# A change to a kernel

A Trainium2 kernel in Tile for eight cores. Each change is traced through the code before it is run; then its result is given, and at the end why.

## The inputs

From the reference program:

~~~python
kernel_name = 'mk_prb_d1_jaxref_r4_1b7da6'
~~~

The reference program's inputs, by name, type and shape, before any split over the cores:

~~~text
L0_attn_hidden_states: bfloat16 [1, 2048, 1024]
L0_attn_in_proj_w: bfloat16 [10304, 1024]
L0_attn_conv_weight: bfloat16 [6144, 4]
L0_attn_conv_bias: bfloat16 [6144]
L0_attn_dt_bias: bfloat16 [64]
L0_attn_A_log: bfloat16 [64]
L0_attn_D: bfloat16 [64]
L0_attn_norm_weight: bfloat16 [4096]
L0_attn_out_proj_w: bfloat16 [1024, 4096]
L0_ffn_W_base: bfloat16 [1024, 1024]
L0_ffn_b_base: bfloat16 [1024]
L0_ffn_W_router: bfloat16 [8, 1024]
L0_ffn_A: bfloat16 [8, 16, 1024]
L0_ffn_B: bfloat16 [8, 1024, 16]
~~~

## The kernel

This version passes the check below. Lines that stand in the diff are not repeated here, as marked.

~~~python
import concourse.bass as bass
import concourse.tile as tile
from concourse import mybir
from concourse.masks import make_identity
BF = mybir.dt.bfloat16
F32 = mybir.dt.float32
ALU = mybir.AluOpType
ACT = mybir.ActivationFunctionType
ALL = ("core_a", "core_b", "hbm")
RG = [list(range(8))]
L = 2048
DM = 1024
W = 512
NW = L // W
T = W // 8
Q = 128
NQ = W // Q
# ... lines 18 to 32 stand in the diff
    nc = tc.nc
    V, S, P, PE, SP = nc.vector, nc.scalar, nc.gpsimd, nc.tensor, nc.sync
    hs = ins["L0_attn_hidden_states"]
    in_w = ins["L0_attn_in_proj_w"]
    cw, cb = ins["L0_attn_conv_weight"], ins["L0_attn_conv_bias"]
    out = outs[0]
# ... lines 39 to 50 stand in the diff
        ident = const.tile([128, 128], BF, name="ident")
        make_identity(nc, ident[:])
        identf = const.tile([128, 128], F32, name="identf")
        make_identity(nc, identf[:])
        tri = const.tile([128, 128], F32, name="tri")
# ... lines 56 to 73 stand in the diff
            inc = cc.remote_dma_broadcast_einops(out, in_, remote_sem=sem, **pattern)
            cc.wait_inc(sem, inc, acquire=[out])
        sstack = ExitStack()
        st = sstack.enter_context(tc.sbuf_pool(name="st", bufs=1))
        xr = []
        for q in range(2):
            t = st.tile([128, DM], BF, name=f"xr{q}")
            for j in range(2):
# ... lines 82 to 89 stand in the diff
            SP.dma_start(out=t[:], in_=in_w[bass.ds(base, 128), :])
            raw[c] = t
        row_base = {c: pid * 512 + (4096 + c * 128) for c in range(4)}
        row_base[4] = pid * 128 + 8192
# ... lines 94 to 107 stand in the diff
        SP.dma_start(out=cwb[:, 0:4, :], in_=cw[bass.ds(pid * 512, 512), :].rearrange("(a p) k -> p a k", p=128))
        SP.dma_start(out=cwb[:, 4, :], in_=cw[bass.ds(pid * 128 + 4096, 128), :])
        SP.dma_start(out=cwb[:, 5, :], in_=cw[bass.ds(pid * 128 + 5120, 128), :])
# ... lines 111 to 146 stand in the diff
            for j in range(2):
                V.bn_stats(stats[:, j, :], xr[q][:, 512 * j:512 * j + 512])
# ... lines 149 to 162 stand in the diff
        def gather_xn(w):
            exchange(xn[w][:], mine[w // 2][:, w % 2], repeat="R p k f -> S p R k f")
        gather_xn(0)
        gather_xn(1)
        win = {}
        flip = [0]
        def evac(dst, src):
            flip[0] += 1
            if flip[0] % 3:
                V.tensor_copy(out=dst, in_=src)
            else:
                S.activation(dst, src, ACT.Copy)
        def transpose_rows(src_of, n, name):
            tp = bank(name, "acc", BF, [128, KT, 128], bufs=2)
# ... lines 177 to 231 stand in the diff
            V.tensor_scalar(out=nm[:], in0=m8[:, 0:1], scalar1=-1.0, scalar2=None, op0=ALU.mult)
            ex = st.tile([128, 9], F32, name="ex", bufs=2)
            S.activation(ex[:, 0:8], lg[:], ACT.Exp, bias=nm[:])
            S.activation(ex[:, 8:9], m8[:, 1:2], ACT.Exp, bias=nm[:])
            den = st.tile([128, 1], F32, name="den", bufs=2)
            V.tensor_scalar(out=den[:], in0=ex[:, 8:9], scalar1=1.0, scalar2=0.5, op0=ALU.add, op1=ALU.mult)
            V.reciprocal(den[:], den[:])
            wt = st.tile([128, 8], F32, name="wt", bufs=2)
            V.scalar_tensor_tensor(out=wt[:], in0=lg[:], scalar=m8[:, 1:2], in1=ex[:, 0:8], op0=ALU.is_ge, op1=ALU.mult)
            V.tensor_scalar(out=wt[:], in0=wt[:], scalar1=den[:], scalar2=None, op0=ALU.mult)
            hw = st.tile([128, 8, 16], BF, name="hw", bufs=2)
            V.tensor_tensor(out=hw[:], in0=hp[:, 0:128].rearrange("p (e r) -> p e r", e=8),
# ... lines 244 to 298 stand in the diff
            S.activation(pr[:, 3, :], acc[:], ACT.Identity, scale=cwf[:, c, 3:4])
            P.tensor_copy(out=carry[:, c, :], in_=h[:, W:W + 3])
            for k in range(3):
                V.tensor_scalar(out=pr[:, k, :], in0=h[:, k:k + W], scalar1=cwf[:, c, k:k + 1], scalar2=None,
                                op0=ALU.mult)
            V.tensor_tensor(out=pr[:, 0:2, :], in0=pr[:, 0:2, :], in1=pr[:, 2:4, :], op=ALU.add)
            V.tensor_tensor(out=conv_out[w][:, c, :], in0=pr[:, 0, :], in1=pr[:, 1, :], op=ALU.add)
# ... lines 306 to 364 stand in the diff
            tp = bank("tps", "tr", BF, [128, 5, 128])
            for c in range(5):
# ... lines 367 to 402 stand in the diff
                    h = 2 * p4 + hh
                    PE.matmul(yp[64 * hh:64 * hh + 64, p4, :], xdt[:, h, :], M[:, h, :], start=True, stop=first)
                if not first:
                    for hh in range(2):
                        h = 2 * p4 + hh
                        PE.matmul(yp[64 * hh:64 * hh + 64, p4, :], state["bf"][:, h, :], ce[:, h, :],
                                  start=False, stop=True)
            if not last:
                sp = bank("sp", "S", F32, [128, 8, 64])
                PE.matmul(sp[:].rearrange("p a b -> p (a b)"), bt[:], xw[:].rearrange("p a b -> p (a b)"),
                          start=True, stop=True)
                if first:
                    sn = state["f"] = wb2.tile([128, 8, 64], F32, name="sn", bufs=1)
                    V.tensor_copy(out=sn[:], in_=sp[:])
                else:
                    sn = state["f"]
                    P.tensor_tensor(out=sn[:], in0=sn[:], in1=eb[:, :, Q - 1:Q].to_broadcast([128, 8, 64]), op=ALU.mult)
                    V.tensor_tensor(out=sn[:], in0=sn[:], in1=sp[:], op=ALU.add)
# ... lines 421 to 502 stand in the diff
~~~

## The check

Each version is built for the chip and then run in the instruction-level simulator with its race detector on. The run must end, and the outputs must be finite and agree with the reference within bounds. A version can fail by a data race, a semaphore race, a deadlock, NaN or inf, wrong values, a read of memory that it has not written, or a refusal by the build. The simulator fills memory that was never written with NaN and refuses most reads of bytes that still belong to an earlier tile. Tile gives a tile its slot at its first write; tiles of one tag take their slots in the order in which the code first writes them, while other ready work may be reordered; a deadlock over slots is found when the kernel is built.

## Change 1, to the kernel above

~~~diff
--- before.py
+++ after.py
@@ -18,15 +18,17 @@
 KT = DM // 128
 NT = 6
 EPS = 1e-5
-NSEM = 4 + 1 + 4 + 4 + 4
+PIECES = [(0, 0, 4), (1, 0, 4), (2, 0, 4), (3, 0, 2), (3, 2, 1), (3, 3, 1)]
+NSEM = NW + 2 + 2 * len(PIECES)
+EXPS, SILU = "natural_log_exp_and_others", "silu_and_others"
 def input_shard_spec():
     return {
-        "L0_attn_dt_bias": (ALL,),
         "L0_attn_A_log": (ALL,),
         "L0_attn_D": (ALL,),
         "L0_attn_norm_weight": (ALL,),
         "L0_attn_out_proj_w": (None, ALL),
-        "L0_ffn_W_base": (None, ALL),
+        "L0_ffn_W_base": (ALL, None),
+        "L0_ffn_b_base": (ALL,),
         "L0_ffn_B": (None, ALL, None),
     }
 def kernel(tc, ins, outs):
@@ -39,12 +41,16 @@
     pid = SP.partition_id()
     from contextlib import ExitStack
     with ExitStack() as es:
-        es.enter_context(nc.allow_low_precision("bf16 intermediates")) if hasattr(nc, "allow_low_precision") else None
         const = es.enter_context(tc.sbuf_pool(name="const", bufs=1))
         keep = es.enter_context(tc.sbuf_pool(name="keep", bufs=1))
         xn = [keep.tile([128, 8, KT, T], BF, name=f"xn{w}") for w in range(NW)]
-        wo = keep.tile([128, 8, 4, DM], BF, name="wo")
-        recv = [keep.tile([128, 8, 4, T], BF, name=f"recv{w}") for w in range(NW)]
+        recv = [keep.tile([128, 8, NQ, 128], BF, name=f"recv{w}") for w in range(2)]
+        g0 = keep.tile([128, 8, KT, T], BF, name="g0")
+        hwt_all = keep.tile([128, 8, NW, T], BF, name="hwt_all")
+        rdt = keep.tile([128, 8, 2, 8], F32, name="rdt")
+        wo = keep.tile([128, 4, DM], BF, name="wo")
+        wbt = keep.tile([128, KT + 1, 128], BF, name="wbt")
+        resb = keep.tile([128, NW * NQ, 128], BF, name="resb")
         ps = es.enter_context(tc.psum_pool(name="ps", bufs=1))
         def bank(name, tag, dtype=F32, shape=None, bufs=1):
             return ps.tile(shape or [128, 512], dtype, name=name, tag=tag, bufs=bufs)
@@ -56,18 +62,16 @@
         P.memset(tri[:], 1.0)
         P.affine_select(out=tri[:], in_=tri[:], compare_op=ALU.is_ge, fill=0.0, base=0,
                         pattern=[[1, 128]], channel_multiplier=-1)
-        ones = const.tile([128, 128], BF, name="ones")
-        P.memset(ones[:], 1.0 / 512.0)
-        epst = const.tile([128, 1], F32, name="epst")
-        V.memset(epst[:], EPS)
+        one = const.tile([128, 1], BF, name="one")
+        P.memset(one[:], 1.0)
         onet = const.tile([128, 1], F32, name="onet")
         V.memset(onet[:], 1.0)
-        wstack = ExitStack()
-        wbp = wstack.enter_context(tc.sbuf_pool(name="wbp", bufs=1, side="right"))
-        wb = wbp.tile([128, 8, DM + 128], BF, name="wb")
+        mhalf = const.tile([128, 1], F32, name="mhalf")
+        V.memset(mhalf[:], -0.5)
+        wa = es.enter_context(tc.sbuf_pool(name="wa", bufs=2))
         cc = es.enter_context(tc.collective(
             replica_groups=RG, sems=NSEM,
-            shared_outs=[t[:] for t in (*xn, *recv, wo, wb)]))
+            shared_outs=[t[:] for t in (*xn, *recv, g0, hwt_all, rdt)]))
         free_sems = list(cc.sems)
         def exchange(out, in_, **pattern):
             sem = free_sems.pop(0)
@@ -82,8 +86,15 @@
                 SP.dma_start(out=t[64 * j:64 * j + 64, :],
                              in_=hs[0, bass.ds(pid * T + (2 * q + j) * W, T), :])
             xr.append(t)
-        wdt_raw = st.tile([8, DM], BF, name="wdt_raw")
-        SP.dma_start(out=wdt_raw[:], in_=in_w[bass.ds(pid * 8 + 10240, 8), :])
+        dtr_raw = st.tile([72, DM], BF, name="dtr_raw")
+        S.dma_start(out=dtr_raw[0:64, :], in_=in_w[10240:10304, :])
+        S.dma_start(out=dtr_raw[64:72, :], in_=ins["L0_ffn_W_router"][:, :])
+        a_raw = st.tile([128, DM], BF, name="a_raw")
+        S.dma_start(out=a_raw[:], in_=ins["L0_ffn_A"][:, :, :].rearrange("e r d -> (e r) d"))
+        dtb = const.tile([128, 64], BF, name="dtb")
+        S.dma_start(out=dtb[:], in_=ins["L0_attn_dt_bias"][:].partition_broadcast(128))
+        alog = const.tile([128, 8], BF, name="alog")
+        S.dma_start(out=alog[:], in_=ins["L0_attn_A_log"][:].partition_broadcast(128))
         raw = {}
         def load_rows(c, base):
             t = st.tile([128, DM], BF, name=f"raw{c}", tag="raw", bufs=5)
@@ -94,14 +105,7 @@
         row_base[5] = pid * 128 + 9216
         for c in range(4):
             row_base[6 + c] = pid * 512 + c * 128
-        order = [4, 5, 0, 1, 2, 3, 6, 7, 8, 9]
-        for c in order[:2]:
-            load_rows(c, row_base[c])
-        dtb = const.tile([128, 8], BF, name="dtb")
-        SP.dma_start(out=dtb[:], in_=ins["L0_attn_dt_bias"][:].partition_broadcast(128))
-        alog = const.tile([128, 8], BF, name="alog")
-        SP.dma_start(out=alog[:], in_=ins["L0_attn_A_log"][:].partition_broadcast(128))
-        for c in order[2:6]:
+        for c in (4, 5, 0, 1, 2, 3):
             load_rows(c, row_base[c])
         cwb = const.tile([128, NT, 4], BF, name="cwb")
         cbb = const.tile([128, NT], BF, name="cbb")
@@ -111,36 +115,23 @@
         SP.dma_start(out=cbb[:, 0:4], in_=cb[bass.ds(pid * 512, 512)].rearrange("(a p) -> p a", p=128))
         SP.dma_start(out=cbb[:, 4:5], in_=cb[bass.ds(pid * 128 + 4096, 128)].rearrange("(a p) -> p a", p=128))
         SP.dma_start(out=cbb[:, 5:6], in_=cb[bass.ds(pid * 128 + 5120, 128)].rearrange("(a p) -> p a", p=128))
-        for c in order[6:]:
+        for c in (6, 7, 8, 9):
             load_rows(c, row_base[c])
-        wb_raw = st.tile([128, KT, 128], BF, name="wb_raw")
-        SP.dma_start(out=wb_raw[:], in_=ins["L0_ffn_W_base"][:, :].rearrange("(a p) i -> p a i", p=128))
+        wb_raw = st.tile([128, DM], BF, name="wb_raw")
+        SP.dma_start(out=wb_raw[:], in_=ins["L0_ffn_W_base"][:, :])
         bm_raw = st.tile([128, 8, 16], BF, name="bm_raw")
         SP.dma_start(out=bm_raw[:], in_=ins["L0_ffn_B"][:, :, :].rearrange("e o r -> o e r"))
-        a_raw = st.tile([128, DM], BF, name="a_raw")
-        SP.dma_start(out=a_raw[:], in_=ins["L0_ffn_A"][:, :, :].rearrange("e r d -> (e r) d"))
-        r_raw = st.tile([8, DM], BF, name="r_raw")
-        SP.dma_start(out=r_raw[:], in_=ins["L0_ffn_W_router"][:, :])
-        wo_raw = []
-        for i in range(4):
-            t = st.tile([128, KT, 128], BF, name=f"wo_raw{i}", tag="raw", bufs=5)
-            SP.dma_start(out=t[:], in_=ins["L0_attn_out_proj_w"][:, 128 * i:128 * i + 128].rearrange("(a p) i -> p a i", p=128))
-            wo_raw.append(t)
+        wo_raw = st.tile([128, KT, 512], BF, name="wo_raw")
+        SP.dma_start(out=wo_raw[:], in_=ins["L0_attn_out_proj_w"][:, :].rearrange("(a p) i -> p a i", p=128))
         nwb = const.tile([128, 4], BF, name="nwb")
         SP.dma_start(out=nwb[:], in_=ins["L0_attn_norm_weight"][:].rearrange("(a p) -> p a", p=128))
         dsb = const.tile([128, 4], BF, name="dsb")
         for h in range(2):
             SP.dma_start(out=dsb[64 * h:64 * h + 64, :],
                          in_=ins["L0_attn_D"][:].rearrange("(j two) -> two j", two=2)[h, :].partition_broadcast(64))
-        bias = wbp.tile([128, 512], BF, name="bias")
-        for h in range(2):
-            SP.dma_start(out=bias[64 * h:64 * h + 64, :],
-                         in_=ins["L0_ffn_b_base"][512 * h:512 * h + 512].partition_broadcast(64))
-        xres = wbp.tile([128, NW, 512], BF, name="xres")
-        for w in range(NW):
-            for h in range(2):
-                SP.dma_start(out=xres[64 * h:64 * h + 64, w, :],
-                             in_=hs[0, bass.ds(pid * T + w * W, T), 512 * h:512 * h + 512])
+        bias = st.tile([128, 128], BF, name="bias")
+        SP.dma_start(out=bias[:], in_=ins["L0_ffn_b_base"][:].partition_broadcast(128))
+        SP.dma_start(out=resb[:], in_=hs[0, :, bass.ds(pid * 128, 128)].rearrange("(a p) c -> p a c", p=128))
         mine = []
         for q in range(2):
             stats = st.tile([128, 2, 6], F32, name="stats", bufs=2)
@@ -149,14 +140,14 @@
             mv = st.tile([128, 2], F32, name="mv", bufs=2)
             V.bn_aggr(mv[:], stats[:].rearrange("p a b -> p (a b)"))
             rs = st.tile([128, 1], F32, name="rs", bufs=2)
-            S.activation(rs[:], mv[:, 1:2], ACT.Ln, bias=epst[:])
-            S.activation(rs[:], rs[:], ACT.Exp, scale=-0.5)
+            V.tensor_scalar(out=rs[:], in0=mv[:, 1:2], scalar1=EPS, scalar2=None, op0=ALU.add)
+            P.tensor_tensor(out=rs[:], in0=rs[:], in1=mhalf[:], op=ALU.pow)
             xq = xr[q]
             V.tensor_scalar(out=xq[:], in0=xr[q][:], scalar1=mv[:, 0:1], scalar2=rs[:], op0=ALU.subtract, op1=ALU.mult)
             tp = bank("tpx", "tr", BF, [128, KT, 2, T])
             for k in range(KT):
                 PE.transpose(tp[:, k, :, :].rearrange("p a b -> p (a b)"), xq[:, 128 * k:128 * k + 128], ident[:])
-            m = wbp.tile([128, 2, KT, T], BF, name=f"mine{q}")
+            m = st.tile([128, 2, KT, T], BF, name=f"mine{q}")
             V.tensor_copy(out=m[:, 0], in_=tp[:, :, 0, :])
             S.activation(m[:, 1], tp[:, :, 1, :], ACT.Copy)
             mine.append(m)
@@ -177,55 +168,46 @@
             for k in range(KT):
                 PE.transpose(tp[:, k, :n], src_of(k), ident[:n, :n])
             return tp
-        wdt = keep.tile([128, KT, 8], BF, name="wdt")
-        tp = transpose_rows(lambda k: wdt_raw[:, 128 * k:128 * k + 128], 8, "tpd")
-        V.tensor_copy(out=wdt[:], in_=tp[:, :, 0:8])
-        for c in order:
+        def make_win(c):
             tp = transpose_rows(lambda k: raw[c][:, 128 * k:128 * k + 128], 128, "tpw")
             win[c] = keep.tile([128, KT, 128], BF, name=f"win{c}")
             evac(win[c][:], tp[:])
-        wbs = st.tile([128, DM + 128], BF, name="wbs")
-        tp = transpose_rows(lambda k: wb_raw[:, k, :], 128, "tpb")
-        evac(wbs[:, 0:DM], tp[:].rearrange("p k a -> p (k a)"))
-        tp = bank("tpm", "acc", BF, [128, KT, 128], bufs=2)
-        PE.transpose(tp[:, 0, :], bm_raw[:].rearrange("p e r -> p (e r)"), ident[:])
-        evac(wbs[:, DM:DM + 128], tp[:, 0, :])
-        exchange(wb[:], wbs[:], repeat="R p f -> S p R f")
-        gather_xn(2)
-        gather_xn(3)
-        nw = const.tile([128, 4], F32, name="nw")
-        V.tensor_copy(out=nw[:], in_=nwb[:])
-        wos = st.tile([128, 4, DM], BF, name="wos")
-        for i in range(4):
-            tp = transpose_rows(lambda k: wo_raw[i][:, k, :], 128, "tpo")
-            V.tensor_scalar(out=wos[:, i, :], in0=tp[:].rearrange("p k a -> p (k a)"), scalar1=nw[:, i:i + 1],
-                            scalar2=None, op0=ALU.mult)
-            exchange(wo[:, :, i, :], wos[:, i, :], repeat="R p f -> S p R f")
+        art = st.tile([128, KT, 200], BF, name="art")
+        tp = transpose_rows(lambda k: dtr_raw[:, 128 * k:128 * k + 128], 72, "tpd")
+        V.tensor_copy(out=art[:, :, 128:200], in_=tp[:, :, 0:72])
+        tp = transpose_rows(lambda k: a_raw[:, 128 * k:128 * k + 128], 128, "tpa")
+        evac(art[:, :, 0:128], tp[:])
+        make_win(4)
+        make_win(5)
+        dtbf = const.tile([128, 64], F32, name="dtbf")
+        V.tensor_copy(out=dtbf[:], in_=dtb[:])
         av = const.tile([128, 8], F32, name="av")
         S.activation(av[:], alog[:], ACT.Exp)
         V.tensor_scalar(out=av[:], in0=av[:], scalar1=-1.0, scalar2=None, op0=ALU.mult)
-        cwf = const.tile([128, NT, 4], F32, name="cwf")
-        V.tensor_copy(out=cwf[:], in_=cwb[:])
-        cbf = const.tile([128, NT], F32, name="cbf")
-        V.tensor_copy(out=cbf[:], in_=cbb[:])
-        dsf = const.tile([128, 4], F32, name="dsf")
-        V.tensor_copy(out=dsf[:], in_=dsb[:])
-        dtbf = const.tile([128, 8], F32, name="dtbf")
-        V.tensor_copy(out=dtbf[:], in_=dtb[:])
-        art = st.tile([128, KT, 136], BF, name="art")
-        tp = transpose_rows(lambda k: a_raw[:, 128 * k:128 * k + 128], 128, "tpa")
-        evac(art[:, :, 0:128], tp[:])
-        tp = transpose_rows(lambda k: r_raw[:, 128 * k:128 * k + 128], 8, "tpr")
-        V.tensor_copy(out=art[:, :, 128:136], in_=tp[:, :, 0:8])
-        hwt = []
+        sdt = st.tile([128, 8, 2, 8], F32, name="sdt")
+        hps = []
         for q in range(2):
-            hp = bank("hp", "misc", F32, [128, 136])
+            hp = bank("hp", "out", F32, [128, 200], bufs=2)
             for k in range(KT):
                 for j in range(2):
                     PE.matmul(hp[64 * j:64 * j + 64, :], mine[q][:, j, k, :], art[:, k, :],
                               start=(k == 0), stop=(k == KT - 1))
+            hps.append(hp)
+            z = st.tile([128, 64], F32, name="z", bufs=2)
+            V.tensor_tensor(out=z[:], in0=hp[:, 128:192], in1=dtbf[:], op=ALU.add)
+            e = st.tile([128, 64], F32, name="ze", bufs=2)
+            V.tensor_scalar(out=e[:], in0=z[:], scalar1=-1.0, scalar2=None, op0=ALU.mult)
+            V.tensor_tensor(out=e[:], in0=e[:], in1=z[:], op=ALU.min)
+            S.activation(e[:], e[:], ACT.Exp)
+            S.activation(e[:], e[:], ACT.Ln, bias=onet[:])
+            V.scalar_tensor_tensor(out=sdt[:, :, q, :], in0=z[:].rearrange("p (s h) -> p s h", s=8), scalar=0.0,
+                                   in1=e[:].rearrange("p (s h) -> p s h", s=8), op0=ALU.max, op1=ALU.add)
+        exchange(rdt[:], sdt[:], rearrange="R p S q h -> S p R q h")
+        hwt = st.tile([128, NW, T], BF, name="hwt")
+        for q in range(2):
+            hp = hps[q]
             lg = st.tile([128, 8], F32, name="lg", bufs=2)
-            V.tensor_copy(out=lg[:], in_=hp[:, 128:136])
+            V.tensor_copy(out=lg[:], in_=hp[:, 192:200])
             m8 = st.tile([128, 8], F32, name="m8", bufs=2)
             V.max(out=m8[:], in_=lg[:])
             nm = st.tile([128, 1], F32, name="nm", bufs=2)
@@ -244,55 +226,70 @@
                             in1=wt[:].unsqueeze(2).to_broadcast([128, 8, 16]), op=ALU.mult)
             tp = bank("tph", "tr", BF, [128, 128])
             PE.transpose(tp[:], hw[:].rearrange("p e r -> p (e r)"), ident[:])
-            t = wbp.tile([128, 2, T], BF, name=f"hwt{q}")
-            V.tensor_copy(out=t[:].rearrange("p a b -> p (a b)"), in_=tp[:])
-            hwt.append(t)
-        sstack.close()
-        wa = es.enter_context(tc.sbuf_pool(name="wa", bufs=2, reuse_waits="tile"))
-        EXPS, SILU = "natural_log_exp_and_others", "silu_and_others"
+            V.tensor_copy(out=hwt[:, 2 * q:2 * q + 2, :].rearrange("p a b -> p (a b)"), in_=tp[:])
+        gather_xn(2)
+        exchange(hwt_all[:], hwt[:], repeat="R p w f -> S p R w f")
+        gather_xn(3)
+        for c in (0, 1, 2, 3):
+            make_win(c)
+        da = const.tile([128, 8, 2, 8], F32, name="da")
+        V.tensor_tensor(out=da[:], in0=rdt[:], in1=av[:].unsqueeze(1).unsqueeze(1).to_broadcast([128, 8, 2, 8]),
+                        op=ALU.mult)
+        ident2 = const.tile([128, 2, 128], F32, name="ident2")
+        tri2 = const.tile([128, 2, 128], F32, name="tri2")
+        P.memset(ident2[:], 1.0)
+        P.memset(tri2[:], 1.0)
+        for b in range(2):
+            for r in range(2):
+                pp = slice(64 * b, 64 * b + 64)
+                for t, ops in ((tri2, (1,)), (ident2, (1, -1))):
+                    for sgn in ops:
+                        P.affine_select(out=t[pp, r, :], in_=t[pp, r, :], compare_op=ALU.is_ge, fill=0.0,
+                                        base=-sgn * 64 * r, pattern=[[sgn, 128]], channel_multiplier=-sgn)
+        def whole(src, mat, name, dst):
+            pt = bank(name, "misc", F32, [128, 2, NQ, 16])
+            for b in range(2):
+                pp = slice(64 * b, 64 * b + 64)
+                view = src[pp].rearrange("p (j r) q h -> p r j (q h)", r=2)
+                for r in range(2):
+                    PE.matmul(pt[:, b], mat[pp, r, :], view[:, r], start=(r == 0), stop=(r == 1))
+            V.tensor_copy(out=dst[:], in_=pt[:])
+        dtc = const.tile([128, 2, NQ, 16], F32, name="dtc")
+        cum = const.tile([128, 2, NQ, 16], F32, name="cum")
+        whole(da, tri2, "cp", cum)
+        whole(rdt, ident2, "dtp", dtc)
+        ct = bank("ct", "misc", F32, [128, 128])
+        PE.transpose(ct[:], cum[:].rearrange("p a b c -> p (a b c)"), identf[:])
+        cts = st.tile([128, 128], F32, name="cts")
+        V.tensor_copy(out=cts[:], in_=ct[:])
+        dram = es.enter_context(tc.tile_pool(name="dram", bufs=1, space=bass.MemoryType.DRAM))
+        dr = dram.tile([128, 128], F32, name="dr")
+        SP.dma_start(out=dr[:], in_=cts[:])
+        def heads(t, w, j):
+            return t[:, w % 2, j, 8 * (w // 2):8 * (w // 2) + 8]
+        cwf = const.tile([128, NT, 4], F32, name="cwf")
+        V.tensor_copy(out=cwf[:], in_=cwb[:])
+        cbf = const.tile([128, NT], F32, name="cbf")
+        V.tensor_copy(out=cbf[:], in_=cbb[:])
+        dsf = const.tile([128, 4], F32, name="dsf")
+        V.tensor_copy(out=dsf[:], in_=dsb[:])
+        nw = const.tile([128, 4], F32, name="nw")
+        V.tensor_copy(out=nw[:], in_=nwb[:])
         carry = const.tile([128, NT, 3], BF, name="carry")
         P.memset(carry[:], 0.0)
-        dram = es.enter_context(tc.tile_pool(name="dram", bufs=2, space=bass.MemoryType.DRAM))
-        conv_out, pend, gates, scal = {}, {}, {}, {}
+        manual = es.enter_context(tc.manual_schedule(engines={mybir.EngineType.Activation}))
+        conv_out, gates = {}, {}
+        es_eb, es_E = {}, {}
         def proj(w, c):
             acc = bank("acc", "acc", bufs=2)
             for k in range(KT):
                 PE.matmul(acc[:], win[c][:, k, :], xn[w][:, :, k, :], start=(k == 0), stop=(k == KT - 1))
             return acc
-        def do_dt(w):
-            dp = bank("dp", "misc", F32, [128, NQ, 8])
-            for j in range(NQ):
-                for k in range(KT):
-                    for r in range(2):
-                        PE.matmul(dp[64 * r:64 * r + 64, j, :], xn[w][:, 2 * j + r, k, :], wdt[:, k, :],
-                                  start=(k == 0), stop=(k == KT - 1))
-            z = wa.tile([128, NQ, 8], F32, name="z")
-            V.tensor_tensor(out=z[:], in0=dp[:], in1=dtbf[:].unsqueeze(1).to_broadcast([128, NQ, 8]), op=ALU.add)
-            e = wa.tile([128, NQ, 8], F32, name="ze")
-            S.activation(e[:], z[:], ACT.Abs)
-            S.activation(e[:], e[:], ACT.Exp, scale=-1.0)
-            S.activation(e[:], e[:], ACT.Ln, bias=onet[:])
-            dt = wa.tile([128, NQ, 8], F32, name="dt")
-            V.scalar_tensor_tensor(out=dt[:], in0=z[:], scalar=0.0, in1=e[:], op0=ALU.max, op1=ALU.add)
-            da = wa.tile([128, NQ, 8], F32, name="da")
-            V.tensor_tensor(out=da[:], in0=dt[:], in1=av[:].unsqueeze(1).to_broadcast([128, NQ, 8]), op=ALU.mult)
-            cp = bank("cp", "misc", F32, [128, NQ * 8])
-            PE.matmul(cp[:], tri[:], da[:].rearrange("p a b -> p (a b)"), start=True, stop=True)
-            cum = wa.tile([128, NQ * 8], F32, name="cum")
-            V.tensor_copy(out=cum[:], in_=cp[:])
-            ct = bank("ct", "misc", F32, [NQ * 8, 128])
-            PE.transpose(ct[:], cum[:], identf[:])
-            cts = wa.tile([NQ * 8, 128], F32, name="cts")
-            V.tensor_copy(out=cts[:], in_=ct[:])
-            dr = dram.tile([NQ * 8, 128], F32, name="dr")
-            SP.dma_start(out=dr[:], in_=cts[:])
-            scal[w] = (dt, cum, dr)
         def unit(w, c):
             if w not in conv_out:
                 conv_out[w] = wa.tile([128, NT, W], BF, name="cv")
-                pend[w] = {}
             acc = proj(w, c)
-            h = wa.tile([128, 3 + W], BF, name="h", bufs=2)
+            h = wa.tile([128, 3 + W], BF, name="h")
             P.tensor_copy(out=h[:, 0:3], in_=carry[:, c, :])
             S.activation(h[:, 3:], acc[:], ACT.Copy)
             pr = wa.tile([128, 4, W], BF, name="pr")
@@ -306,59 +303,71 @@
         def silu(w, c):
             t = conv_out[w]
             S.activation(t[:, c, :], t[:, c, :], ACT.Silu, bias=cbf[:, c:c + 1])
-        def gate_raw(w, c):
+        def gate(w, c):
             if w not in gates:
-                gates[w] = wa.tile([128, 4, W], BF, name="sg", bufs=1)
+                gates[w] = wa.tile([128, 4, W], BF, name="sg")
             acc = proj(w, 6 + c)
-            S.activation(gates[w][:, c, :], acc[:], ACT.Copy)
-        manual = es.enter_context(tc.manual_schedule(engines={mybir.EngineType.Activation}))
-        do_dt(0)
-        S.preload_act_table_set(SILU)
-        for n, c in enumerate((4, 5, 0, 1, 2, 3)):
-            unit(0, c)
-            if n:
-                silu(0, (4, 5, 0, 1, 2, 3)[n - 1])
-        silu(0, 3)
-        S.preload_act_table_set(EXPS)
-        ffn = []
-        for w in range(NW):
-            fp = bank("fp", "fin")
-            m = mine[w // 2]
-            for k in range(KT + 1):
-                for h in range(2):
-                    if k < KT:
-                        lhs = m[:, w % 2, k, :]
-                        rhs = wb[:, k, 512 * h:512 * h + 512]
-                    else:
-                        lhs = hwt[w // 2][:, w % 2, :]
-                        rhs = wb[:, 4 * h:4 * h + 4, DM:DM + 128]
-                    PE.matmul(fp[64 * h:64 * h + 64, :], lhs, rhs, start=(k == 0), stop=(k == KT))
-            f32 = wbp.tile([128, 512], F32, name="f32", bufs=1)
-            V.tensor_tensor(out=f32[:], in0=fp[:], in1=xres[:, w, :], op=ALU.add)
-            f = keep.tile([128, 512], BF, name=f"ffn{w}")
-            P.tensor_tensor(out=f[:], in0=f32[:], in1=bias[:], op=ALU.add)
-            ffn.append(f)
-        wstack.close()
-        wb2 = es.enter_context(tc.sbuf_pool(name="wb2", bufs=2, reuse_waits="tile"))
-        state = {}
-        sends = {}
-        ready = {}
-        def prep(w, j):
-            dt, cum, dr = scal[w]
-            cv = conv_out[w]
-            t0 = j * Q
-            sl = slice(t0, t0 + Q)
+            S.activation(gates[w][:, c, :], acc[:], ACT.Silu)
+        def exps(w, j):
+            row = (w % 2) * 64 + j * 16 + (w // 2) * 8
             cumb = wa.tile([128, 8, Q], F32, name="cumb")
-            SP.dma_start(out=cumb[:], in_=dr[8 * j:8 * j + 8, :].partition_broadcast(128))
-            eb = wb2.tile([128, 8, Q], BF, name="eb")
+            SP.dma_start(out=cumb[:], in_=dr[row:row + 8, :].partition_broadcast(128))
+            eb = wa.tile([128, 8, Q], BF, name="eb", bufs=6)
             S.activation(eb[:], cumb[:], ACT.Exp)
             P.tensor_tensor(out=cumb[:], in0=cumb[:],
-                            in1=cum[:, 8 * j:8 * j + 8].unsqueeze(2).to_broadcast([128, 8, Q]), op=ALU.subtract)
+                            in1=heads(cum, w, j).unsqueeze(2).to_broadcast([128, 8, Q]), op=ALU.subtract)
             P.affine_select(out=cumb[:], in_=cumb[:], compare_op=ALU.is_ge, fill=-1.0e30, base=0,
                             pattern=[[0, 8], [1, Q]], channel_multiplier=-1)
-            E = wb2.tile([128, 8, Q], BF, name="E")
+            es_eb[w, j] = eb
+            E = wa.tile([128, 8, Q], BF, name="E", bufs=6)
+            es_E[w, j] = (E, cumb)
+        def exps2(w, j):
+            E, cumb = es_E[w, j]
             S.activation(E[:], cumb[:], ACT.Exp)
-            dx = wb2.tile([128, 4, Q], BF, name="dx", bufs=1)
+        S.preload_act_table_set(EXPS)
+        order = (4, 5, 0, 1, 2, 3)
+        for n, c in enumerate(order):
+            unit(0, c)
+            if n < 4:
+                exps(0, n)
+            if 0 < n < 5:
+                exps2(0, n - 1)
+        S.preload_act_table_set(SILU)
+        for c in order:
+            silu(0, c)
+        for c in (6, 7, 8, 9):
+            make_win(c)
+            gate(0, c - 6)
+        tp = transpose_rows(lambda k: wb_raw[:, 128 * k:128 * k + 128], 128, "tpb")
+        V.tensor_copy(out=wbt[:, 0:KT, :], in_=tp[:])
+        tp = bank("tpm", "acc", BF, [128, 128], bufs=2)
+        PE.transpose(tp[:], bm_raw[:].rearrange("p e r -> p (e r)"), ident[:])
+        V.tensor_copy(out=wbt[:, KT, :], in_=tp[:])
+        for i in range(4):
+            tp = transpose_rows(lambda k: wo_raw[:, k, 128 * i:128 * i + 128], 128, "tpo")
+            V.tensor_scalar(out=wo[:, i, :], in0=tp[:].rearrange("p k a -> p (k a)"), scalar1=nw[:, i:i + 1],
+                            scalar2=None, op0=ALU.mult)
+        P.tensor_tensor(out=resb[:], in0=resb[:], in1=bias[:].unsqueeze(1).to_broadcast([128, NW * NQ, 128]),
+                        op=ALU.add)
+        def ffn(w):
+            fp = bank("fp", "out", F32, [128, NQ, 128], bufs=2)
+            for t in range(NQ):
+                for k in range(KT + 1):
+                    for r in range(2):
+                        lhs = xn[w][:, 2 * t + r, k, :] if k < KT else hwt_all[:, 2 * t + r, w, :]
+                        PE.matmul(fp[64 * r:64 * r + 64, t, :], lhs, wbt[:, k, :], start=(k == 0), stop=(k == KT))
+            rw = resb[:, NQ * w:NQ * w + NQ, :]
+            V.tensor_tensor(out=rw, in0=fp[:], in1=rw, op=ALU.add)
+        ffn(0)
+        sstack.close()
+        wb2 = es.enter_context(tc.sbuf_pool(name="wb2", bufs=2, reuse_waits="tile"))
+        state, ready, sends = {}, {}, {}
+        piece_of = {(w, j): (n, w, j0, nj) for n, (w, j0, nj) in enumerate(PIECES) for j in range(j0, j0 + nj)}
+        def prep(w, j):
+            cv = conv_out[w]
+            sl = slice(j * Q, j * Q + Q)
+            eb, E = es_eb[w, j], es_E[w, j][0]
+            dx = wb2.tile([128, 4, Q], BF, name="dx")
             for p4 in range(4):
                 P.tensor_scalar(out=dx[:, p4, :], in0=cv[:, p4, sl], scalar1=dsf[:, p4:p4 + 1], scalar2=0.0,
                                 op0=ALU.mult, op1=ALU.add)
@@ -367,36 +376,29 @@
                 PE.transpose(tp[:, c, :], cv[:, c, sl], ident[:])
             xdt = wb2.tile([128, 8, 64], BF, name="xdt")
             V.tensor_tensor(out=xdt[:], in0=tp[:, 0:4, :].rearrange("p a (b c) -> p (a b) c", b=2),
-                            in1=dt[:, j, :].unsqueeze(2).to_broadcast([128, 8, 64]), op=ALU.mult)
+                            in1=heads(dtc, w, j).unsqueeze(2).to_broadcast([128, 8, 64]), op=ALU.mult)
             bt = wb2.tile([128, 128], BF, name="bt")
             S.activation(bt[:], tp[:, 4, :], ACT.Copy)
             cbp = bank("cbp", "misc", F32, [128, 128])
             PE.matmul(cbp[:], cv[:, 4, sl], cv[:, 5, sl], start=True, stop=True)
             cbs = wb2.tile([128, 128], BF, name="cbs")
             S.activation(cbs[:], cbp[:], ACT.Copy)
+            M = wb2.tile([128, 8, Q], BF, name="M")
+            V.tensor_tensor(out=M[:], in0=E[:], in1=cbs[:].unsqueeze(1).to_broadcast([128, 8, Q]), op=ALU.mult)
             first = (w == 0 and j == 0)
             last = (w == NW - 1 and j == NQ - 1)
             ce = xw = None
             if not first:
-                ce = wb2.tile([128, 8, Q], BF, name="ce", bufs=1)
+                ce = wb2.tile([128, 8, Q], BF, name="ce")
                 V.tensor_tensor(out=ce[:], in0=eb[:], in1=cv[:, 5, sl].unsqueeze(1).to_broadcast([128, 8, Q]),
                                 op=ALU.mult)
             if not last:
                 xw = wb2.tile([128, 8, 64], BF, name="xw")
-                V.tensor_tensor(out=xw[:], in0=xdt[:], in1=E[:, :, Q - 1:Q].to_broadcast([128, 8, 64]), op=ALU.mult)
-            M = E
-            V.tensor_tensor(out=M[:], in0=E[:], in1=cbs[:].unsqueeze(1).to_broadcast([128, 8, Q]), op=ALU.mult)
+                P.tensor_tensor(out=xw[:], in0=xdt[:], in1=E[:, :, Q - 1:Q].to_broadcast([128, 8, 64]), op=ALU.mult)
             ready[w, j] = (eb, dx, xdt, bt, M, ce, xw)
         def main(w, j):
             eb, dx, xdt, bt, M, ce, xw = ready.pop((w, j))
             first, last = ce is None, xw is None
-            half, jj = j // 2, j % 2
-            if j == 0:
-                sends[w] = wb2.tile([128, 8, 4, T], BF, name="send", bufs=1)
-            if jj == 0:
-                state["y"] = wb2.tile([128, 4, 256], BF, name="y", bufs=1)
-                state["ysq"] = wb2.tile([128, 4, 256], BF, name="ysq", bufs=1)
-            y, ysq = state["y"], state["ysq"]
             yp = bank("yp", "Y", F32, [128, 4, Q])
             for p4 in range(4):
                 for hh in range(2):
@@ -421,82 +423,102 @@
                 sb = wb2.tile([128, 8, 64], BF, name="sb")
                 V.tensor_copy(out=sb[:], in_=sn[:])
                 state["bf"] = sb
-            ysl = slice(jj * Q, jj * Q + Q)
-            V.tensor_tensor(out=y[:, :, ysl], in0=yp[:], in1=dx[:], op=ALU.add)
-        def square(w, j):
-            ysl = slice((j % 2) * Q, (j % 2) * Q + Q)
-            S.activation(state["ysq"][:, :, ysl], state["y"][:, :, ysl], ACT.Square)
-        def post(w, half):
-            y, ysq, send = state["y"], state["ysq"], sends[w]
-            vp = bank("vp", "var", F32, [128, 256])
-            for p4 in range(4):
-                PE.matmul(vp[:], ones[:], ysq[:, p4, :], start=(p4 == 0), stop=(p4 == 3))
-            rf = wb2.tile([128, 256], F32, name="rf", bufs=1)
-            S.activation(rf[:], vp[:], ACT.Ln, bias=epst[:])
-            rb = wb2.tile([128, 256], BF, name="rb", bufs=1)
-            S.activation(rb[:], rf[:], ACT.Exp, scale=-0.5)
-            V.tensor_tensor(out=y[:], in0=y[:], in1=gates[w][:, :, 256 * half:256 * half + 256], op=ALU.mult)
-            V.tensor_tensor(out=send[:, 4 * half:4 * half + 4, :, :].rearrange("p s i t -> p i s t"),
-                            in0=y[:].rearrange("p i (s t) -> p i s t", s=4),
-                            in1=rb[:].rearrange("p (s t) -> p s t", s=4).unsqueeze(1).to_broadcast([128, 4, 4, T]),
-                            op=ALU.mult)
-            if half == 1:
-                exchange(recv[w][:], send[:], rearrange="R p S i t -> S p R i t")
-        def do_final(w):
-            fp = bank("fo", "fin")
+            y = wb2.tile([128, 4, Q], BF, name="y")
+            V.tensor_tensor(out=y[:], in0=yp[:], in1=dx[:], op=ALU.add)
+            yg = wb2.tile([128, 4, Q], BF, name="yg")
+            V.tensor_tensor(out=yg[:], in0=y[:], in1=gates[w][:, :, j * Q:j * Q + Q], op=ALU.mult)
+            state[w, j] = (y, yg)
+        def post(w, j):
+            n, _, j0, nj = piece_of[w, j]
+            y, yg = state.pop((w, j))
+            if j == j0:
+                sends[n] = wb2.tile([128, 8, nj, 128], BF, name="send", tag="send", bufs=2,
+                                    padded_shape=[128, 8, NQ, 128])
+            send = sends[n]
+            ysq = wb2.tile([128, 4, Q], BF, name="ysq")
+            S.activation(ysq[:], y[:], ACT.Square)
+            vp = bank("vp", "misc", F32, [128, 1])
+            for i in range(4):
+                PE.matmul(vp[:], ysq[:, i, :], one[:], start=(i == 0), stop=(i == 3))
+            rs = wb2.tile([128, 1], F32, name="rsd")
+            V.tensor_scalar(out=rs[:], in0=vp[:], scalar1=1.0 / 512.0, scalar2=EPS, op0=ALU.mult, op1=ALU.add)
+            P.tensor_tensor(out=rs[:], in0=rs[:], in1=mhalf[:], op=ALU.pow)
+            for h in range(2):
+                op = bank("op", "out", F32, [128, 4, 128], bufs=2)
+                for i in range(4):
+                    PE.matmul(op[:].rearrange("p a b -> p (a b)"), yg[:, i, :], wo[:, i, 512 * h:512 * h + 512],
+                              start=(i == 0), stop=(i == 3))
+                dst = send[:, 4 * h:4 * h + 4, j - j0, :]
+                if h == 0:
+                    V.tensor_scalar(out=dst, in0=op[:], scalar1=rs[:], scalar2=None, op0=ALU.mult)
+                else:
+                    S.activation(dst, op[:], ACT.Identity, scale=rs[:])
+            if j == j0 + nj - 1:
+                r = recv[w % 2][:, :, j0:j0 + nj, :]
+                exchange(r, send[:], rearrange="R p S t c -> S p R t c")
+        def final(n):
+            w, j0, nj = PIECES[n]
+            fp = bank("fo", "out", F32, [128, nj, 128], bufs=2)
             for r in range(8):
-                for i in range(4):
-                    for h in range(2):
-                        PE.matmul(fp[64 * h:64 * h + 64, :], recv[w][:, r, i, :], wo[:, r, i, 512 * h:512 * h + 512],
-                                  start=(r == 0 and i == 0), stop=(r == 7 and i == 3))
-            o = wb2.tile([128, 512], BF, name="o", bufs=1)
-            V.tensor_tensor(out=o[:], in0=fp[:], in1=ffn[w][:], op=ALU.add)
-            g = xn[w][:].rearrange("p r k t -> p r (k t)")
-            exchange(g, o[:], repeat="R p f -> S p R f")
-            for h in range(2):
-                SP.dma_start(
-                    out=out[0, w * W:(w + 1) * W, 512 * h:512 * h + 512].rearrange("(r t) c -> t r c", r=8),
-                    in_=g[64 * h:64 * h + 64, :, :])
+                PE.matmul(fp[:].rearrange("p a b -> p (a b)"), ident[:],
+                          recv[w % 2][:, r, j0:j0 + nj, :].rearrange("p a b -> p (a b)"),
+                          start=(r == 0), stop=(r == 7))
+            o = wb2.tile([128, nj, 128], BF, name="o", tag="o", padded_shape=[128, NQ, 128])
+            V.tensor_tensor(out=o[:], in0=fp[:], in1=resb[:, NQ * w + j0:NQ * w + j0 + nj, :], op=ALU.add)
+            buf = xn[w - 1] if w else g0
+            g = buf[:].rearrange("p r k t -> p (r k t)")[:, 1024 * j0:1024 * (j0 + nj)].rearrange(
+                "p (r t c) -> p r t c", r=8, t=nj)
+            exchange(g, o[:], repeat="R p t c -> S p R t c")
+            for t in range(nj):
+                t0 = w * W + (j0 + t) * 128
+                SP.dma_start(out=out[0, t0:t0 + 128, :].rearrange("p (r c) -> p r c", r=8), in_=g[:, :, t, :])
         prep(0, 0)
         for w in range(NW):
             more = w + 1 < NW
             for j in range(NQ):
-                if j == 0 and more:
-                    do_dt(w + 1)
                 if j < NQ - 1:
                     prep(w, j + 1)
-                if j == 2:
-                    post(w, 0)
                 main(w, j)
                 if j == 0:
+                    if w:
+                        post(w - 1, NQ - 1)
                     if more:
-                        unit(w + 1, 4)
-                        unit(w + 1, 5)
-                    gate_raw(w, 0)
-                    gate_raw(w, 1)
+                        S.preload_act_table_set(EXPS)
+                        for c in order[:3]:
+                            unit(w + 1, c)
                 elif j == 1:
+                    post(w, 0)
                     if more:
-                        unit(w + 1, 0)
-                        unit(w + 1, 1)
-                    gate_raw(w, 2)
-                    gate_raw(w, 3)
-                    S.preload_act_table_set(SILU)
-                    S.activation(gates[w][:], gates[w][:], ACT.Silu)
+                        exps(w + 1, 0)
+                        unit(w + 1, order[3])
+                        exps(w + 1, 1)
+                        exps2(w + 1, 0)
+                        unit(w + 1, order[4])
+                        exps2(w + 1, 1)
+                        unit(w + 1, order[5])
+                    if w:
+                        final(w - 1)
+                elif j == 2:
+                    post(w, 1)
                     if more:
-                        for c in (4, 5, 0, 1):
+                        exps(w + 1, 2)
+                        gate_acc = None
+                        exps(w + 1, 3)
+                        exps2(w + 1, 2)
+                        exps2(w + 1, 3)
+                        S.preload_act_table_set(SILU)
+                        for c in order:
                             silu(w + 1, c)
-                    S.preload_act_table_set(EXPS)
-                elif j == 2 and more:
-                    unit(w + 1, 2)
-                    unit(w + 1, 3)
-                    S.preload_act_table_set(SILU)
-                    silu(w + 1, 2)
-                    silu(w + 1, 3)
-                    S.preload_act_table_set(EXPS)
-                elif j == 3 and more:
-                    prep(w + 1, 0)
-                square(w, j)
-            post(w, 1)
-            if w >= 1:
-                do_final(w - 1)
-        do_final(NW - 1)
+                        gate(w + 1, 0)
+                        ffn(w + 1)
+                    else:
+                        final(3)
+                else:
+                    post(w, 2)
+                    if more:
+                        for c in range(1, 4):
+                            gate(w + 1, c)
+                        prep(w + 1, 0)
+        post(NW - 1, NQ - 1)
+        final(4)
+        final(5)
~~~

### Trace

1. Hunks in order.
- Constants: PIECES, NSEM = 4 + 2 + 2·6 = 18; `W_base` and `b_base` sharded by output row, `dt_bias` whole.
- Pools: two `recv`, plus `g0`, `hwt_all`, `rdt`, `wbt`, `resb`; `wa` opened earlier; low-precision permission removed.
- Loads: `dtr_raw`, `a_raw`, `dtb`, `alog` move to the S queue; `wo_raw` becomes one tile.
- Layer norm: `pow` on P replaces Ln/Exp.
- Router and dt: both go through `hp` [128,200], tag "out"; `rdt` exchanged.
- `whole()`: new cumulative sums into tag "misc"; `dr` written once.
- Main loop: `exps`, `exps2`, `gate`, `ffn`, per-chunk `post`, per-piece `final`.

2. PSUM banks. The visible tags are tr 1, acc 2, misc 1, out 2, Y 1, S 1: eight, with fin and var gone. The largest tiles are 2 KiB (`tpx`, bf16: 8·2·64·2 = 2048 bytes; `op`: 4·128·4 = 2048). They fit.

3. Exchanges against NSEM. Four `gather_xn`, `rdt`, `hwt_all`, six sends from `post`, six from `final`: 18. `free_sems.pop(0)` never reuses one.

4. Space, in bytes.
- keep: xn 32768, recv 16384, g0 8192, hwt_all 4096, rdt 512, wo 8192, wbt 2304, resb 4096, win 20480: 97024.
- wa: cv 12288, h about 2112, pr 8192, sg 8192, cumb 8192, eb 12288, E 12288: 63552.
- const: about 5824.
- wb2: nine names at 2048 (18432), bt and cbs 1024, M and ce 8192, send 16384, rsd 64: 44096.

The sum is about 210496 against about 208 KiB. It fits by about 2.3 KiB. `st`, about 40 KiB, is smaller than wb2 and closed before it.

5. Does `rdt` carry the right tokens? Source R sends partition 64j+t, q, for window 2q+j. In `view`, `"p (j r) q h -> p r j (q h)"` takes source 2j+r, which holds half r of chunk j. b picks the window parity, so column (b, j, q, h) matches `heads` and `row = (w % 2) * 64 + j * 16 + (w // 2) * 8`. For w=3, j=3 the row is 64+48+8 = 120, and rows 120..127 exist. The values agree.

6. How does `whole` write its bank? `pt` is [128,2,4,16] F32, 512 bytes, one bank. The line is `PE.matmul(pt[:, b], mat[pp, r, :], view[:, r], start=(r == 0), stop=(r == 1))` with `pp = slice(64 * b, 64 * b + 64)`.
- b=0: operands start at partition 0, K=64, so row tile 0; output on all 128 partitions, columns 0..63 (r=0, then r=1).
- b=1: operands start at partition 64, so row tile 64; output on all 128 partitions, columns 64..127 of the same bank.

The column ranges are disjoint and the accumulate flags are sound: b=0's group is closed before b=1's start clears the bits, and data stays. But is the write of b=1 ordered after b=0? Both are on PE, and nothing stands between them but the queue. The Trainium skill's PSUM page says different row tiles may not access one bank at the same time, that software must order them, and that two such TensorE writes into one bank × quadrant raise a collision; it measured that error from four fp32 columns per matmul upward. Each matmul here writes 64 columns.

7. Does queue order save it? The TensorE page gives matmuls on distinct row groups starting a few nanoseconds apart, hence overlapping. Between two TensorE instructions Tile relies on queue order, which suffices except across row tiles. No evacuation comes between: `V.tensor_copy(out=dst[:], in_=pt[:])` follows both b. The conflict is met at `whole(da, tri2, "cp", cum)` and again at `whole(rdt, ident2, "dtp", dtc)`. fp32 operands may slow each matmul but add no wait.

8. Is the same pattern elsewhere? `hp`, `fp` and `yp` write at partitions 64·j, 64·r or 64·hh with 128-row operands: these are column tiles on disjoint quadrants, which are allowed. `transpose_rows` with n=72 starts at partition 0 only. `whole` stands alone.

9. Slots for `exps`. cumb has 2: (0,2) is issued at n=2, after `exps2(0, 0)` at n=1. eb and E have 6: four for w and two for w+1 at j=1; the seventh at j=2 follows main(w,0), the last reader of eb(w,0). sg and cv: two windows live, two slots. No cycle on the Activation order appears.

10. Reuse of `recv[w % 2]`, `xn[w - 1]`, `g0`. Piece 2 reuses recv[0], read by `final(0)` at w=1, j=1 and refilled at w=3, j=0. Could a fast peer write early? Collectives carry ready signals that peers wait for, though their printed form is inside omitted lines. Pieces 3 to 5 use columns from 0, 2048 and 3072 of xn[2]: disjoint, ending at 4096.

11. Names and operands. `rs` is written by V then raised by P with `mhalf`, all SBUF. `state[w, j]` is stored in `main` and popped in `post` one step later. The table sets fit: EXPS precede `exps`, SILU precede `silu` and `gate`. Whether P supports `pow`, and whether any retained operation needs the removed low-precision permission, the Trainium skill does not say; no printed line shows a refusal.

12. Weighing. Values, counts, slots and space hold in the printed lines. The conflict of step 6 occurs during setup, in two consecutive unordered row tiles on one bank, before any output. The forecast is a PSUM bank conflict between PE writes, reported as a data race; the remaining doubt is whether the detector treats the two row tiles as overlapping.

Verdict before the run: it fails with a data race (chance of passing: 36 in 100).

### Result

The version failed with a data race.

~~~text
concourse.bass_interp.WorkerRaceCondition: Worker process crashed during simulation: 2 (exit code 1), 5 (exit code 1), 6 (exit code 1)
Worker 2 raised bass_rust.PsumBankConflict: PSUM bank conflict (core 1): PE WRITE(cp_460) and the earlier PE WRITE(cp_460) both use PSUM bank 5, partitions 0-31, and nothing orders them: the earlier instruction is PE instruction #278 and engine PE is only synchronized with PE instructions through #244. PSUM collision: two Tensor Engine matmuls from different row tiles (stationary operands at SBUF partitions 0 and 64, tiling mode 64x128) write the same PSUM bank quadrant (partitions 0-127 and 0-127) without ordering. The PE array runs different row tiles of one tiling mode concurrently; on trn2 [cut]
Prior Instruction I-462 :  PE Matmult out=[dt.float32@cp_460_set:[[128, 128], [1, 64]]] in=[dt.float32@da_440_set+16:[[128, 64], [32, 4], [1, 16]], dt.float32@tri2_443_set+128:[[256, 64], [1, 128]]] start_tensor_calc=False stop_tensor_calc=True tile_size=(64, 128) tile_position=(0, 0)  layer=timed_kernel
Current Instruction I-463 :  PE Matmult out=[dt.float32@cp_460_set+64:[[128, 128], [1, 64]]] in=[dt.float32@da_440_set+8192:[[128, 64], [32, 4], [1, 16]], dt.float32@tri2_443_set+16384:[[256, 64], [1, 128]]] start_tensor_calc=True stop_tensor_calc=False tile_size=(64, 128) tile_position=(64, 0)  layer=timed_kernel
Prior Instruction Traceback:
File "kernel.py", line 259, in kernel
whole(da, tri2, "cp", cum)
File "kernel.py", line 255, in whole
PE.matmul(pt[:, b], mat[pp, r, :], view[:, r], start=(r == 0), stop=(r == 1))
~~~

## Trying a fix

Steps 6 and 7 found it: in `whole(da, tri2, "cp", cum)`, I-462 is b=0, r=1 from row tile 0, I-463 is b=1, r=0 from row tile 64, both in PSUM bank 5. The message is cut. Each row tile needs its own PSUM tile, in both calls.

~~~diff
--- before.py
+++ after.py
@@ -248,11 +248,11 @@
                                         base=-sgn * 64 * r, pattern=[[sgn, 128]], channel_multiplier=-sgn)
         def whole(src, mat, name, dst):
-            pt = bank(name, "misc", F32, [128, 2, NQ, 16])
             for b in range(2):
+                pt = bank(name, "misc", F32, [128, NQ, 16])
                 pp = slice(64 * b, 64 * b + 64)
                 view = src[pp].rearrange("p (j r) q h -> p r j (q h)", r=2)
                 for r in range(2):
-                    PE.matmul(pt[:, b], mat[pp, r, :], view[:, r], start=(r == 0), stop=(r == 1))
-            V.tensor_copy(out=dst[:], in_=pt[:])
+                    PE.matmul(pt[:], mat[pp, r, :], view[:, r], start=(r == 0), stop=(r == 1))
+                V.tensor_copy(out=dst[:, b], in_=pt[:])
         dtc = const.tile([128, 2, NQ, 16], F32, name="dtc")
         cum = const.tile([128, 2, NQ, 16], F32, name="cum")
~~~

Tag "misc" has one slot, so the tile of b=1 waits for the copy out of b=0, and that copy waits for its matmuls. This orders the row tiles in both calls. No bank, SBUF byte or semaphore is added, and the values stay the same. The remaining risk is a fault hidden behind this early stop, in the reuse of `recv` and `xn` across cores or in the bf16 sums of `resb`. Chance of passing: 75 in 100.

The patched version passed the check.

The run confirms that one PSUM tile per row tile, with the copy between them, clears both calls of `whole`; it shows nothing of a chip, on which the patched version was not run. The patch cures the fault: the two row tiles never write a bank unordered. It gives up their overlap, and each call of `whole` makes two copies out of PSUM where it made one. No printed line shows another place to mend.

## Why change 1 failed

The rule is in the Trainium skill's PSUM page: different row tiles may not write one bank quadrant at once, and software must order them. Disjoint columns do not help. Before the change, `PE.matmul(cp[:], tri[:], da[:].rearrange("p a b -> p (a b)"), start=True, stop=True)` took all 128 rows, so it was a single row tile and queue order sufficed.

A chip would be harmed (not run): that page measured the collision error from four fp32 columns per matmul, and these have 64.

The trace in hindsight. The forecast was right. Step 6 decided it by following the start partitions of both b values into one bank, and step 7 ruled out queue order. Recounted: 18 semaphores, eight banks, 97024 + 63552 + 5824 + 44096 = 210496 bytes, row 120, columns ending at 4096. A clause of step 10 is false: it puts the printed form of the ready signals inside omitted lines, but every marked range stands in the diff and `exchange` is printed whole, with no ready signal in it. Step 9 calls `main(w,0)` the last reader of `eb(w,0)`; for w=0 it does not read it, since the `first` branch leaves `eb` out. The verdict rested on neither.

No printed line settles step 10's question about peers; the patched version keeps the same exchanges and buffers and passed. Step 11 left `pow` and the removed low-precision permission open. The failing version reached simulation, so the build accepted both and the space fits; the patched version keeps both. Step 7's second site, `whole(rdt, ident2, "dtp", dtc)`, is not the one that the printed message names; the patch of `whole` covers both calls.

To carry over. When a change splits a matmul's contraction over partition ranges, check which row tile each operand start gives and whether two row tiles of one tiling mode write the same PSUM bank and quadrants; PE queue order and disjoint columns do not order them.
